# A change to a kernel

A Trainium2 kernel in raw Bass. Each change is traced through the code before it is run; then its result is given, and at the end why.

## The inputs

From the reference program:

~~~python
kernel_name = 'mk_vit_tower_d1_tok_img768_r4_e5d518'
~~~

The reference program's inputs, by name, type and shape:

~~~text
x: float32 [16, 2, 128, 128]
L0_tok_proj_w: float32 [192, 512]
L0_tok_proj_b: float32 [192]
L0_tok_pos_emb: float32 [1, 64, 192]
L0_attn_in_proj_w: float32 [768, 192]
L0_attn_conv_w: float32 [384, 1, 4]
L0_attn_conv_b: float32 [384]
L0_attn_x_proj_w: float32 [80, 384]
L0_attn_dt_proj_w: float32 [384, 48]
L0_attn_dt_proj_b: float32 [384]
L0_attn_A_log: float32 [384, 16]
L0_attn_D: float32 [384]
L0_attn_out_proj_w: float32 [192, 384]
L0_attn_alpha: float32 [384]
L0_attn_feature_gating: float32 [384]
L0_ffn_gate_w: float32 [8, 192]
L0_ffn_w1: float32 [8, 512, 192]
L0_ffn_w2: float32 [8, 192, 512]
L0_ffn_w3: float32 [8, 512, 192]
L0_ffn_ws1: float32 [512, 192]
L0_ffn_ws2: float32 [192, 512]
L0_ffn_ws3: float32 [512, 192]
~~~

## The kernel

This version passes the check below. Parts that the changes do not touch are left out, as marked.

~~~python
import numpy as np
import concourse.bass as bass
import concourse.mybir as mybir
from concourse.alu_op_type import AluOpType as ALU
from contextlib import ExitStack
F32 = mybir.dt.float32
F32R = mybir.dt.float32r
I32 = mybir.dt.int32
U32 = mybir.dt.uint32
ACT = mybir.ActivationFunctionType
AX = mybir.AxisListType
B, C_IN, IMG, PATCH = 16, 2, 128, 16
S = (IMG // PATCH) ** 2
D = 192
DA, DB = 128, D - 128
PD = C_IN * PATCH * PATCH
PK = PD // 128
T = B * S
TT = T // 128
G = 2
GT = T // G
GB = B // G
TPG = TT // G
I = 384
IC = I // 128
N = 16
R = 48
K = 4
NQ = 4
NB = N // NQ
PAIRS = TPG // 2
SLICES = NB * PAIRS
UNIT = 2 * NQ * 128
UNITS = G * IC * SLICES
ROW_B, ROW_C, XP = 64, 96, 112
SLOTS, DBUF = 4, 3
STAGED = 3
POOL_SLICES = 5
E = 8
HID = 512
HC = HID // 128
SLOT_TILES = (2 * T + E * 127) // 128
TILES = TT + SLOT_TILES
ROW = 2 * DA + 4
FIRST_EXPERT, WEIGHT, TOKEN = 2 * DA, 2 * DA + 1, 2 * DA + 3
EPS = 1e-5
PARAMS = K + 1 + 1 + N + 1 + 1 + 1
P_CW, P_CB, P_DTB, P_A, P_D, P_ALPHA, P_FG = 0, K, K + 1, K + 2, K + 2 + N, K + 3 + N, K + 4 + N
def program(nc, xT_d, projT_d, projb_d, pos_d, inT_d, par_d, xpT_d, dtT_d, outT_d, gateT_d, w13T_d, w2T_d, out_d):
    ctx = ExitStack()
    with ctx:
        def sb(name, shape, dt=F32):
            return ctx.enter_context(nc.sbuf_tensor(name, shape, dt))
        def sem(name):
            return ctx.enter_context(nc.semaphore(name))
        c_d = nc.dram_tensor("c_scratch", [G, NB, TPG, NQ, 128], F32).ap()
        rows_d = nc.dram_tensor("rows_scratch", [SLOT_TILES * 128, ROW], F32).ap()
# ... lines 58 to 78 left out
        LATE = 37376
# ... lines 80 to 103 left out
        ysb = place("ysb", [128, 2, D])
# ... lines 105 to 118 left out
        ident = sb("ident", [128, 128])
        ones = sb("ones", [128, 128])
        before = sb("before", [128, 128])
# ... lines 122 to 126 left out
        h0 = sb("h0", [128, TT, D])
        xn = sb("xn", [128, TT, ROW])
# ... lines 129 to 132 left out
        xnT = sb("xnT", [128, 2, T])
# ... lines 134 to 136 left out
        lg = place("lg", [128, TT, E + 2])
        sc = place("sc", [128, TT, E + 2])
        red = place("red", [128, 4, TT])
# ... lines 140 to 150 left out
        posf = place("posf", [128, 2, TT])
        pos_i = place("pos_i", [128, 2, TT], I32)
# ... lines 153 to 169 left out
        ps = ctx.enter_context(nc.psum_tensor("ps", [128, 8, 512], F32))
# ... lines 171 to 179 left out
        low_ok = sem("low_ok")
# ... lines 181 to 188 left out
        rstd_ok = sem("rstd_ok")
        xn_ok = sem("xn_ok")
        ends_ok = sem("ends_ok")
        xn_tr = sem("xn_tr")
        xnT_ok = sem("xnT_ok")
        in_mm = sem("in_mm")
        pads_ok = sem("pads_ok")
# ... lines 196 to 224 left out
        yT_ok = sem("yT_ok")
# ... lines 226 to 233 left out
        lg_ok = sem("lg_ok")
        top_ok = sem("top_ok")
# ... lines 236 to 239 left out
        pos_ok = sem("pos_ok")
# ... lines 241 to 244 left out
        x_high_ok = sem("x_high_ok")
# ... lines 246 to 251 left out
        hT_ok = sem("hT_ok")
        down_mm = sem("down_mm")
        ysb_ok = sem("ysb_ok")
        y_st = [sem(f"y_st{r}") for r in range(2)]
        info_ld = sem("info_ld")
        slots_ok = sem("slots_ok")
        token_ok = sem("token_ok")
# ... lines 259 to 261 left out
        def pair_bank(p):
            return ps[:, 2 * p + 1, 0:2 * D].rearrange("p (q d) -> p q d", q=2)
        def with_output_bank(t):
            return ps[:, FBANK, 0:D] if t < TPG else pair_bank((t - TPG) // 2)[:, t % 2, :]
        ORDER = [(0, 0), (0, 1), (0, 2), (1, 0), (1, 1), (1, 2), (0, 3), (0, 4), (0, 5), (1, 3), (1, 4), (1, 5)]
        PROJ_BANK = [4, 5, 6, 7, 4, 5, 5, 6, 7, 7, 7, 7]
        YBANK, FBANK = 6, 7
# ... lines 269 to 277 left out
        sum_v = out_d.rearrange("(s p) d -> s p d", p=128)
        HALVES = [(0, 0), (0, 1), (8, 0), (1, 0), (2, 0), (2, 1), (3, 0), (3, 1), (4, 1), (1, 1), (4, 0), (5, 0),
                  (5, 1), (6, 0), (6, 1), (7, 0), (7, 1), (8, 1)]
        IN_SCAN, BY_POOL = 2, 5
        ENDS = [v for v in range(len(HALVES)) if HALVES[v][1]]
        def converted_at(s):
            first = CONVERTED + 2 * (s - FIRST_STEP)
            return range(first, min(first + 2, len(HALVES)))
        def low_at(s):
            first = BY_POOL + 1 + 2 * (s - FIRST_STEP)
            return range(first, min(first + 2, len(HALVES)))
        def high_part(act, v):
            e, half = HALVES[v]
            act.wait_ge(raw_ld[v], 16 * (1 + half))
            if half == 0:
                act.activation(w13[:, e, 0, :], w13_raw[e][:, 0, :], ACT.Copy).then_inc(high_ok, 1)
                return
            slot = ENDS.index(v) % STAGED
            if ENDS.index(v) >= STAGED:
                act.wait_ge(low_ok, ENDS[ENDS.index(v) - STAGED] + 1)
            act.activation(ends_high[DB:, slot, :], w13_raw[e][DB:, 1, :], ACT.Copy)
            act.activation(w13[0:DB, e, 2, :], w13_raw[e][0:DB, 1, :], ACT.Copy).then_inc(high_ok, 1)
        def low_part(eng, v):
            e, half = HALVES[v]
            eng.wait_ge(high_ok, v + 1)
            wait(eng, low_ok, v)
            rows, high = (slice(DB, 128), ends_high[DB:, ENDS.index(v) % STAGED, :].bitcast(F32)) if half else (
                slice(0, 128), w13[:, e, 0, :].bitcast(F32))
            eng.tensor_tensor(w13[rows, e, 1 + half, :], w13_raw[e][rows, half, :], high,
                              ALU.subtract).then_inc(low_ok, 1)
        def wait(eng, signal, count):
            if not isinstance(count, int) or count > 0:
                eng.wait_ge(signal, count)
        def early_x(s):
            if s < 2:
                return ps[:, YBANK:FBANK + 1, 128 * s:128 * (s + 1)]
            return xnT[:, :, 128 * s:128 * (s + 1)]
        block = ctx.enter_context(nc.Block())
        FIRST_STEP, CONVERTED = 2, 10
        LOOP_START = TT + 5
        assert (TILES - 2 - LOOP_START) % 2 == 0
        def stage_loop(eng, parts, between):
            def step(s, r, ends):
                for lag, part in parts:
                    if not ends or 0 <= s + lag < TILES:
                        part(s + lag, (r + lag) % 2)
            for s in range(FIRST_STEP, LOOP_START):
                between(s)
                step(s, s % 2, True)
            with eng.Fori(0, (TILES - 2 - LOOP_START) // 2) as j:
                for s in range(LOOP_START, LOOP_START + 2):
                    step(j * 2 + s, s % 2, False)
            for s in range(TILES - 2, TILES + 1):
                step(s, s % 2, True)
        @block.sync
        def _(sp):
# ... lines 334 to 368 left out
            LAST = UNITS - SLICES
# ... lines 370 to 407 left out
            load_half(17)
            sp.wait_ge(cs_ok, UNITS - 2)
            for e in range(5, E + 1):
                load_w2(e)
            def load_rows(n, r):
                wait(sp, xs_tr, n - 1)
                sp.dma_start(xs[:, r, :], rows_v[n][:, 0:2 * DA]).then_inc(xs_ld[r], 16)
            def store_shared(n):
                sp.wait_ge(ysb_ok, n + 1)
                sp.dma_start(sum_v[n], ysb[:, n % 2, :]).then_inc(y_st[n % 2], 16)
            EARLY = TT // 2 + 1
            for n in range(EARLY):
                store_shared(n)
            sp.wait_ge(scat_st, 16 * 2 * TT)
            for n in range(2):
                load_rows(n, n)
            sp.dma_start(info[:, :, :], rows_v[:, :, 2 * DA:].rearrange("s p d -> p s d")).then_inc(info_ld, 16)
            for n in range(EARLY, TT - 1):
                store_shared(n)
            for n in range(2, 4):
                load_rows(n, n % 2)
            store_shared(TT - 1)
            load_rows(4, 0)
            with sp.Fori(0, (SLOT_TILES - 5) // 2) as j:
                for n in range(5, 7):
                    load_rows(j * 2 + n, n % 2)
            sp.wait_ge(sum_st, 16 * SLOT_TILES)
        def inverse_deviation(pool, chain, n):
            pool.wait_ge(aggr_ok, n + 1)
            sl = slice(TPG * (n % G), TPG * (n % G) + TPG)
            if n == G:
                pool.tensor_scalar(negmean[:, :], mv[:, sl, 0], -1.0, None, ALU.mult)
            chain(pool.tensor_scalar(veps[:, sl], mv[:, sl, 1], EPS, 1.0, ALU.add, ALU.mult))
            pool.tensor_tensor(rstd[:, sl], veps[:, sl], neghalf[:, :], ALU.pow).then_inc(rstd_ok, 1)
# ... lines 442 to 455 left out
        def _(pool):
            link = [0]
            def chain(ins):
                link[0] += 1
                ins.then_inc(pool_c, 1)
                pool.wait_ge(pool_c, link[0])
# ... lines 462 to 485 left out
            for n in range(UNITS):
# ... lines 487 to 493 left out
                if n == 42:
                    inverse_deviation(pool, chain, G)
            pool.wait_ge(cs_ok, UNITS)
            for v in range(IN_SCAN, BY_POOL):
                low_part(pool, v)
            pool.wait_ge(low_ok, BY_POOL)
            inverse_deviation(pool, chain, G + 1)
            pool.wait_ge(pos_ok, 1)
            for t in range(TT):
                for k in range(2):
                    pool.indirect_dma_start(
                        out=rows_d, out_offset=bass.IndirectOffsetOnAxis(ap=pos_i[:, k, t:t + 1], axis=0),
                        in_=xn[:, t, :], in_offset=None).then_inc(scat_st, 16)
            def add_result(n, s, r):
                pool.tensor_copy(token_r[:, r:r + 1], token[:, n]).then_inc(token_ok, 1)
                pool.wait_ge(ysb_ok, s + 1)
                wait(pool, sum_st, s * 16 + 16 * -TT)
                pool.wait_ge(token_ok, s + (1 - TT))
                pool.sem_inc(add_start, 1)
                pool.indirect_dma_start(
                    out=out_d, out_offset=bass.IndirectOffsetOnAxis(ap=token_r[:, r:r + 1], axis=0),
                    in_=ysb[:, r, :], in_offset=None, compute_op=ALU.add).then_inc(sum_st, 16)
            pool.wait_ge(slots_ok, 1)
            for r in range(2):
                pool.wait_ge(y_st[r], 16 * TT // 2)
            add_result(slice(0, 1), TT, 0)
            with pool.Fori(0, SLOT_TILES // 2) as j:
                for n in range(1, 3):
                    add_result(bass.ds(j * 2 + n, 1), j * 2 + (n + TT), n % 2)
        def transposed_to_sbuf(act, n):
            g = n % G
            act.wait_ge(xn_tr, n + 1)
            banks, end = ((2, 3), DB) if n < G else ((4 if n > G else YBANK, FBANK), 128)
            act.activation(xnT[:, 0, g * GT:(g + 1) * GT], ps[:, banks[0], :], ACT.Copy).then_inc(xnT_ok, 1)
            if n <= G:
                act.activation(xnT[0:end, 1, g * GT:(g + 1) * GT], ps[0:end, banks[1], :], ACT.Copy).then_inc(xnT_ok, 1)
            if n >= G:
                act.wait_ge(xnT_ok, 2 * (n + 1))
        @block.scalar
        def _(act):
            link = [0]
            def chain(ins):
                link[0] += 1
                ins.then_inc(act_c, 1)
                act.wait_ge(act_c, link[0])
# ... lines 539 to 610 left out
            def y_transposed(z):
                act.wait_ge(nsum_mm, SLICES * (z + 1))
                if z >= 2:
                    act.wait_ge(ysum_mm, z - 1)
                act.activation(yT(z), summed_banks(z), ACT.Copy).then_inc(yT_ok, 1)
# ... lines 616 to 681 left out
            for t in range(TPG):
                last = act.activation(xn[:, t, 0:D], xn[:, t, 0:D], ACT.Copy, scale=rstd[:, t:t + 1]).then_inc(xn_ok, 1)
            act.wait_ge(xn_ok, TPG * (G + 1))
            act.activation(xn[:, 0:TPG, D:2 * DA], xn[:, 0:TPG, DA:D], ACT.Copy).then_inc(ends_ok, 1)
            for v in (3, 4):
                high_part(act, v)
            transposed_to_sbuf(act, G)
            def x_high(s, r):
                wait(act, up_c, s - 1)
                if isinstance(s, int) and s < TT:
                    source = early_x(s)
                else:
                    act.wait_ge(xs_tr, s + (1 - TT))
                    source = ps[:, 4, 0:256].rearrange("p (k n) -> p k n", k=2)
                act.activation(xs_high[:, r, :, :], source, ACT.Copy).then_inc(x_high_ok, 1)
            def silu(s, r):
                act.wait_ge(up_a, s + 1)
                wait(act, hm_ok, s - 1)
                act.activation(sa[:, r, :], ps[:, r, :], ACT.Silu).then_inc(sa_ok, 1)
            def h_copy(s, r):
                act.wait_ge(hm_tr, s + 1)
                act.activation(hT[:, r, :, :], ps[:, 5, :].rearrange("p (c n) -> p c n", c=HC),
                               ACT.Copy).then_inc(hT_ok, 1)
            def between(s):
                for v in converted_at(s):
                    high_part(act, v)
            x_high(0, 0)
            x_high(1, 1)
            act.preload_act_table_set("silu_and_others")
            for v in (5, 6):
                high_part(act, v)
            act.wait_ge(dbu_mm, UNITS)
            y_transposed(G * IC - 1)
            high_part(act, 7)
            silu(0, 0)
            high_part(act, 8)
            x_high(2, 0)
            silu(1, 1)
            high_part(act, 9)
            h_copy(0, 0)
            transposed_to_sbuf(act, G + 1)
            x_high(3, 1)
            act.preload_act_table_set("natural_log_exp_and_others")
            act.wait_ge(lmax_ok, 1)
            act.activation(sc[:, :, :], lg[:, :, :], ACT.Exp).then_inc(lexp_ok, 1)
            silu(2, 0)
            h_copy(1, 1)
            stage_loop(act, [(1, silu), (2, x_high), (0, h_copy)], between)
        @block.vector
        def _(dve):
            link = [0]
            def chain(ins):
                link[0] += 1
                ins.then_inc(dve_c, 1)
                dve.wait_ge(dve_c, link[0])
# ... lines 737 to 755 left out
            def normed(n):
                dve.wait_ge(rstd_ok, n + 1)
                for t in range(TPG * (n % G), TPG * (n % G) + TPG):
                    dve.tensor_scalar(xn[:, t, 0:D], h0[:, t, :], mv[:, t, 0:1], rstd[:, t:t + 1],
                                      ALU.subtract, ALU.mult).then_inc(xn_ok, 1)
                if n >= G:
                    dve.wait_ge(xn_ok, TPG * (n + 1))
                    tiles = slice(TPG * (n % G), TPG * (n % G) + TPG)
                    dve.tensor_copy(xn[:, tiles, D:2 * DA], xn[:, tiles, DA:D]).then_inc(ends_ok, 1)
            dve.memset(hp[:, :, :, :, 0:K - 1].rearrange("p g i b s -> p (g i b) s"), 0.0).then_inc(pads_ok, 1)
            dve.wait_ge(ld_pos, 48)
            chain(dve.tensor_tensor(posb[:, :], posb[:, :], projb[:, :], ALU.add))
# ... lines 768 to 828 left out
            def gated_sum(z):
                g, i = z // IC, z % IC
                dve.wait_ge(ysum_mm, z + 1)
                dve.wait_ge(gate_ok, g + 1)
                dve.tensor_tensor(sg[:, g, i, :], ps[:, YBANK, :], sg[:, g, i, :], ALU.mult).then_inc(y_ok, 1)
# ... lines 834 to 859 left out
            def second_rows():
                for p in range(2):
                    pair_with_output(p)
                for t in range(TPG, TT):
                    dve.wait_ge(h1_ok, TPG + (t - TPG) // 2 + 1)
                    last = dve.bn_stats(stats[:, t, :], h0[:, t, :])
                chain(last)
                for t in range(TPG, TT):
                    last = dve.bn_aggr(mv[:, t, :], stats[:, t, :])
                last.then_inc(aggr_ok, 1)
            def read_logits(g):
                dve.wait_ge(lg_mm, g + 1)
                tiles = slice(TPG * g, TPG * (g + 1))
                dve.tensor_copy(lg[:, tiles, 0:E], ps[:, 4, 0:TPG * E].rearrange("p (t e) -> p t e", t=TPG)
                                ).then_inc(lg_ok, 1)
            def largest(g):
                dve.wait_ge(lg_ok, g + 1)
                for t in range(TPG * g, TPG * (g + 1)):
                    last = dve.max(m8[:, t, :], lg[:, t, 0:E])
                last.then_inc(top_ok, 1)
            def largest_at(g):
                dve.wait_ge(top_ok, g + 1)
                for t in range(TPG * g, TPG * (g + 1)):
                    last = dve.max_index(ix[:, t, :], m8[:, t, :], lg[:, t, 0:E])
                chain(last)
            def shifted_logits():
                chain(dve.tensor_copy(lg[:, :, E:E + 2], m8[:, :, 0:2]))
                dve.tensor_tensor(lg[:, :, :], lg[:, :, :], m8[:, :, 0:1].to_broadcast([128, TT, E + 2]),
                                  ALU.subtract).then_inc(lmax_ok, 1)
            def one_hots():
                chain(dve.tensor_copy(ixf[:, :, :], ix[:, :, 0:2].rearrange("p t k -> p k t")))
                chain(dve.tensor_tensor(
                    hot[:, :, :, :].rearrange("p k t e -> p (k t) e"),
                    iota[:, 0:E].unsqueeze(1).to_broadcast([128, 2 * TT, E]),
                    ixf[:, :, :].rearrange("p k t -> p (k t)").unsqueeze(2).to_broadcast([128, 2 * TT, E]),
                    ALU.is_equal))
                chain(dve.tensor_tensor(msum[:, :, 1:].rearrange("p e t -> p t e"), hot[:, 0, :, :], hot[:, 1, :, :],
                                        ALU.add))
                dve.tensor_tensor_scan(mcum[:, :, :].rearrange("p e t -> p (e t)"),
                                       same_expert[:, :, :].rearrange("p e t -> p (e t)"),
                                       msum[:, :, :].rearrange("p e t -> p (e t)"), 0.0,
                                       ALU.mult, ALU.add).then_inc(mcum_ok, 1)
            def token_weights():
                dve.wait_ge(lexp_ok, 1)
                chain(dve.tensor_reduce(red[:, 1, :], sc[:, :, 0:E], AX.X, ALU.add))
                chain(dve.reciprocal(red[:, 1, :], red[:, 1, :]))
                chain(dve.tensor_tensor(sc[:, :, E:E + 2], sc[:, :, E:E + 2],
                                        red[:, 1, :].unsqueeze(2).to_broadcast([128, TT, 2]), ALU.mult))
                chain(dve.tensor_tensor(red[:, 2, :], sc[:, :, E], sc[:, :, E + 1], ALU.add))
                chain(dve.tensor_scalar(red[:, 2, :], red[:, 2, :], 1e-20, None, ALU.add))
                chain(dve.reciprocal(red[:, 2, :], red[:, 2, :]))
                dve.wait_ge(ids_ok, 1)
                dve.tensor_copy(xn[:, :, FIRST_EXPERT], ixf[:, 0, :])
                chain(dve.tensor_tensor(xn[:, :, WEIGHT:WEIGHT + 2], sc[:, :, E:E + 2],
                                        red[:, 2, :].unsqueeze(2).to_broadcast([128, TT, 2]), ALU.mult))
            def tile_counts():
                dve.wait_ge(rank_mm, 1)
                ranks = ps[:, 4, 0:E * (TT + 1)].rearrange("p (e t) -> p e t", e=E)
                dve.tensor_copy(rank[:, :, :], ranks[:, :, 0:TT].rearrange("p e t -> p t e"))
                chain(dve.tensor_copy(cnt[:, :], ranks[:, :, TT]))
                gt_v = gt[:, :].rearrange("p (e k) -> p e k", k=TT)
                chain(dve.tensor_tensor(gt_v, cnt[:, :].unsqueeze(2).to_broadcast([128, E, TT]),
                                        steps[:, :].unsqueeze(1).to_broadcast([128, E, TT]), ALU.is_gt))
                chain(dve.tensor_reduce(ntile[:, :], gt_v, AX.X, ALU.add))
                chain(dve.tensor_tensor_scan(tend[:, :], ones[:, 0:E], ntile[:, :], 0.0, ALU.mult, ALU.add))
                chain(dve.tensor_tensor(base[:, :], tend[:, :], ntile[:, :], ALU.subtract))
            def slots():
                chain(dve.tensor_scalar(base[:, :], base[:, :], 128.0, None, ALU.mult))
                chain(dve.tensor_tensor(rank[:, :, :], rank[:, :, :],
                                        base[:, :].unsqueeze(1).to_broadcast([128, TT, E]), ALU.add))
                for k in range(2):
                    last = dve.tensor_tensor(hot[:, k, :, :], hot[:, k, :, :], rank[:, :, :], ALU.mult)
                chain(last)
                chain(dve.tensor_reduce(posf[:, :, :], hot[:, :, :, :], AX.X, ALU.add))
                dve.tensor_copy(pos_i[:, :, :], posf[:, :, :]).then_inc(pos_ok, 1)
            def tile_experts():
                chain(dve.tensor_tensor(tcmp[:, :, :], iota[:, :].unsqueeze(2).to_broadcast([128, SLOT_TILES, E]),
                                        tend[:, :].unsqueeze(1).to_broadcast([128, SLOT_TILES, E]), ALU.is_ge))
                chain(dve.tensor_reduce(tef[:, :], tcmp[:, :, :], AX.X, ALU.add))
                chain(dve.tensor_scalar(tef[:, :], tef[:, :], float(E - 1), None, ALU.min))
                dve.tensor_copy(te[:, :], tef[:, :]).then_inc(te_ok, 1)
            def slot_weights():
                dve.wait_ge(info_ld, 16)
                dve.tensor_copy(token[:, :], info[:, :, TOKEN - 2 * DA])
                for k, same in enumerate((ALU.is_equal, ALU.not_equal)):
                    last = dve.tensor_tensor(chosen[:, k, :], info[:, :, FIRST_EXPERT - 2 * DA], tef[:, :], same)
                chain(last)
                for k in range(2):
                    last = dve.tensor_tensor(chosen[:, k, :], chosen[:, k, :], info[:, :, WEIGHT + k - 2 * DA],
                                             ALU.mult)
                chain(last)
                dve.tensor_tensor(weight[:, :], chosen[:, 0, :], chosen[:, 1, :], ALU.add).then_inc(slots_ok, 1)
                dve.wait_ge(slots_ok, 1)
                for r in range(2):
                    dve.wait_ge(y_st[r], 16 * TT // 2)
            def x_low(s, r):
                dve.wait_ge(x_high_ok, s + 1)
                if isinstance(s, int) and s < TT:
                    source = early_x(s)
                else:
                    source = ps[:, 4, 0:256].rearrange("p (k n) -> p k n", k=2)
                dve.tensor_tensor(xs_low[:, r, :, :], source, xs_high[:, r, :, :].bitcast(F32),
                                  ALU.subtract).then_inc(x_low_ok, 1)
            def gated(s, r):
                dve.wait_ge(up_c, s + 1)
                dve.wait_ge(sa_ok, s + 1)
                dve.tensor_tensor(hm[:, r, :], ps[:, 2 + r, :], sa[:, r, :], ALU.mult).then_inc(hm_ok, 1)
            def result(s, r):
                dve.wait_ge(down_mm, s + 1)
                if isinstance(s, int) and s < TT:
                    wait(dve, y_st[r], 16 * (s // 2))
                    dve.tensor_tensor(ysb[:, r, :], ps[:, 6 + r, 0:D], h0[:, s, :], ALU.add).then_inc(ysb_ok, 1)
                    return
                if not isinstance(s, int) or s >= TT + 2:
                    dve.wait_ge(sum_st, s * 16 + -16 * (TT + 1))
                n = slice(s - TT, s - TT + 1) if isinstance(s, int) else bass.ds(s + -TT, 1)
                dve.tensor_tensor(ysb[:, r, :], ps[:, 6 + r, 0:D], weight[:, n].to_broadcast([128, D]),
                                  ALU.mult).then_inc(ysb_ok, 1)
            def between(s):
                if s == FIRST_STEP + 1:
                    tile_experts()
                if s == TT + 1:
                    slot_weights()
                for v in low_at(s):
                    low_part(dve, v)
            read_logits(0)
            dve.wait_ge(cs_ok, UNITS - 1)
            dve.wait_ge(x_high_ok, 2)
            x_low(0, 0)
            x_low(1, 1)
            largest(0)
            largest_at(0)
            gated_sum(G * IC - 1)
            second_rows()
            gated(0, 0)
            x_low(2, 0)
            normed(G + 1)
            dve.wait_ge(xn_tr, G + 2)
            dve.tensor_copy(xnT[:, 1, GT:T], ps[:, FBANK, :]).then_inc(xnT_ok, 1)
            gated(1, 1)
            low_part(dve, BY_POOL)
            read_logits(1)
            largest(1)
            dve.wait_ge(top_ok, G)
            largest_at(1)
            shifted_logits()
            one_hots()
            token_weights()
            tile_counts()
            slots()
            x_low(3, 1)
            result(0, 0)
            gated(2, 0)
            stage_loop(dve, [(1, gated), (2, x_low), (-1, result)], between)
        @block.tensor
        def _(pe):
            def transposes(n):
                g = n % G
                if n < G:
                    banks, end = (2, 3), DB
                else:
                    banks, end = (4 if n > G else YBANK, FBANK), 128
                if n == 1:
                    pe.wait_ge(xnT_ok, 2)
                if n == G:
                    pe.wait_ge(y_ok, G * IC - 1)
                if n == G + 1:
                    pe.wait_ge(lg_ok, 1)
                for q in range(TPG):
                    pe.wait_ge(xn_ok, TPG * n + q + 1)
                    pe.transpose(ps[:, banks[0], 128 * q:128 * (q + 1)], xn[:, TPG * g + q, 0:DA], ident[:, :])
                if n >= G:
                    pe.wait_ge(ends_ok, n - G + 1)
                for q in range(TPG):
                    last = pe.transpose(ps[0:end, banks[1], 128 * q:128 * (q + 1)], xn[:, TPG * g + q, DA:DA + end],
                                        ident[:, :])
                last.then_inc(xn_tr, 1)
            pe.wait_ge(ld_proj, 16)
            for t in range(TT):
# ... lines 1039 to 1049 left out
            PROJ_FREE = {4: 1, 5: 2, 6: 6, 7: 3, 8: 4, 10: 10, 11: 11}
# ... lines 1051 to 1136 left out
            def summed(n):
                z, s = n // SLICES, n % SLICES
                pe.wait_ge(cs_ok, n + 1)
                if s == 0:
                    if z >= 2:
                        pe.wait_ge(yT_ok, z - 1)
                    else:
                        pe.wait_ge(uT_ok, 1) if z == 0 else pe.wait_ge(hidden_ok, 2 * IC + 1)
                for q in range(2):
                    t = 2 * (s % PAIRS) + q
                    for c in range(NQ):
                        at_state = (q * NQ + c) * 128
                        last = pe.matmul(summed_banks(z)[:, 128 * t:128 * (t + 1)],
                                         states[:, n % SLOTS, at_state:at_state + 128], ident[:, :],
                                         start=(s == 0 and q == 0 and c == 0), stop=True, is_transpose=True,
                                         skip_group_check=True)
                last.then_inc(nsum_mm, 1)
            def skip(z):
                g, i = z // IC, z % IC
                if z:
                    pe.wait_ge(y_ok, z)
                else:
                    pe.wait_ge(hidden_ok, 2 * IC + 2)
                if z == G * IC - 1:
                    pe.wait_ge(x_low_ok, 2)
                pe.matmul(ps[:, YBANK, :], diagD[:, i, :], hid[g][:, i, :], start=True, stop=True)
            def sum_after_skip(z):
                pe.wait_ge(yT_ok, z + 1)
                for q in range(TPG):
                    last = pe.matmul(ps[:, YBANK, 128 * q:128 * (q + 1)], yT(z)[:, 128 * q:128 * (q + 1)], ident[:, :],
                                     start=False, stop=True, is_transpose=True, skip_group_check=True)
                last.then_inc(ysum_mm, 1)
# ... lines 1169 to 1178 left out
            def pair_output(p, chunks):
                pe.wait_ge(y_ok, IC + chunks[-1] + 1)
                pe.wait_ge(scan_ok, UNITS - 1 + p)
                for q in range(2):
                    t = 2 * p + q
                    for i in chunks:
                        last = pe.matmul(with_output_bank(TPG + t), sg[:, 1, i, 128 * t:128 * (t + 1)], outT[:, i, :],
                                         start=(q == 0 and i == 0), stop=True, skip_group_check=True)
                if chunks[-1] == IC - 1:
                    last.then_inc(op_mm, 1)
            LAG = SLOTS - 1
# ... lines 1190 to 1210 left out
                    skip(n // SLICES - 1)
                    sum_after_skip(n // SLICES - 1)
            def logits(g):
                pe.wait_ge(xnT_ok, 2 * (G + g + 1))
                for t in range(TPG * g, TPG * (g + 1)):
                    o = ps[:, 4, (t - TPG * g) * E:(t - TPG * g + 1) * E]
                    pe.matmul(o, xnT[:, 0, 128 * t:128 * (t + 1)], gateTa[:, :], start=True, stop=False)
                    last = pe.matmul(o, xnT[0:DB, 1, 128 * t:128 * (t + 1)], gateTb[:, :], start=False, stop=True)
                last.then_inc(lg_mm, 1)
# ... lines 1220 to 1226 left out
            def expert(weights, s):
                if isinstance(s, int) and s < TT:
                    return weights[:, 0]
                n = slice(s - TT, s - TT + 1) if isinstance(s, int) else bass.ds(s + -TT, 1)
                return weights[:, 1:E + 1][:, pe.value_load(te[0:1, n], min_val=0, max_val=E - 1)]
# ... lines 1232 to 1241 left out
            def up_first(s, r, we):
                pe.wait_ge(x_low_ok, s + 1)
                wait(pe, hm_ok, s - 1)
                up_half(s, r, we, 0).then_inc(up_a, 1)
            def up_second(s, r, we):
                up_half(s, r, we, 1).then_inc(up_c, 1)
            def up(s, r):
                we = expert(w13, s)
                up_first(s, r, we)
                up_second(s, r, we)
            def h_transposes(s, r):
                pe.wait_ge(hm_ok, s + 1)
                wait(pe, hT_ok, s)
                for c in range(HC):
                    last = pe.transpose(ps[:, 5, 128 * c:128 * (c + 1)], hm[:, r, 128 * c:128 * (c + 1)], ident[:, :])
                last.then_inc(hm_tr, 1)
            def down(s, r):
                we = expert(w2, s)
                pe.wait_ge(hT_ok, s + 1)
                if isinstance(s, int) and s == 1:
                    pe.wait_ge(xnT_ok, 2 * (G + 2))
                wait(pe, ysb_ok, s - 1)
                for c in range(HC):
                    last = pe.matmul(ps[:, 6 + r, 0:D], hT[:, r, c, :], we[:, c * D:(c + 1) * D],
                                     start=(c == 0), stop=(c == HC - 1))
                last.then_inc(down_mm, 1)
            def ranks():
                pe.wait_ge(mcum_ok, 1)
                pe.wait_ge(consts_ok, 3)
                o = ps[:, 4, 0:E * (TT + 1)]
                pe.matmul(o, ones[:, :], mcum[:, :, :].rearrange("p e t -> p (e t)"), start=True, stop=True)
                pe.matmul(o.rearrange("p (e t) -> p e t", e=E)[:, :, 0:TT], before[:, :], msum[:, :, 1:],
                          start=False, stop=True, skip_group_check=True).then_inc(rank_mm, 1)
            def between(s):
                if s == TT - 1:
                    pe.wait_ge(te_ok, 1)
                    pe.wait_ge(ld_w2, 16 * E)
                    pe.wait_ge(low_ok, len(HALVES))
            shared = w13[:, 0]
            transposes(G)
            summed(UNITS - 3)
            logits(0)
            pair_output(0, range(IC - 1))
            summed(UNITS - 2)
            pair_output(1, range(IC - 1))
            skip(G * IC - 1)
            summed(UNITS - 1)
            sum_after_skip(G * IC - 1)
            pe.wait_ge(ld_w2s, 16)
            pe.wait_ge(low_ok, IN_SCAN)
            up_first(0, 0, shared)
            for p in range(2):
                pair_output(p, range(IC - 1, IC))
            up_second(0, 0, shared)
            pe.wait_ge(h1_ok, TPG + 2)
            up(1, 1)
            h_transposes(0, 0)
            transposes(G + 1)
            down(0, 0)
            logits(1)
            up_first(2, 0, shared)
            h_transposes(1, 1)
            ranks()
            up_second(2, 0, shared)
            stage_loop(pe, [(1, up), (2, x_transposes), (0, h_transposes), (-1, down)], between)
_ARRAYS = ("xT", "projT", "projb", "pos", "inT", "params", "xpT", "dtT", "outT", "gateT", "w13T", "w2T")
def kernel(x, L0_tok_proj_w, L0_tok_proj_b, L0_tok_pos_emb, L0_attn_in_proj_w, L0_attn_conv_w, L0_attn_conv_b,
           L0_attn_x_proj_w, L0_attn_dt_proj_w, L0_attn_dt_proj_b, L0_attn_A_log, L0_attn_D, L0_attn_out_proj_w,
           L0_attn_alpha, L0_attn_feature_gating, L0_ffn_gate_w, L0_ffn_w1, L0_ffn_w2, L0_ffn_w3,
           L0_ffn_ws1, L0_ffn_ws2, L0_ffn_ws3):
    import concourse.bacc as bacc
    from concourse.bass_utils import run_bass_kernel_spmd
    a = np.asarray
    col = lambda v: a(v).reshape(I, 1)
    side = IMG // PATCH
    w1 = np.concatenate([a(L0_ffn_ws1)[None], a(L0_ffn_w1)]).transpose(0, 2, 1)
    w3 = np.concatenate([a(L0_ffn_ws3)[None], a(L0_ffn_w3)]).transpose(0, 2, 1)
    xp = a(L0_attn_x_proj_w)
    laid = {
        "xT": (a(x).reshape(B, C_IN, side, PATCH, side, PATCH).transpose(0, 1, 2, 4, 3, 5)
               .reshape(T, PD).T),
        "projT": a(L0_tok_proj_w).T,
        "projb": a(L0_tok_proj_b),
        "pos": a(L0_tok_pos_emb)[0],
        "inT": a(L0_attn_in_proj_w).T,
        "params": np.concatenate([a(L0_attn_conv_w)[:, 0], col(L0_attn_conv_b), col(L0_attn_dt_proj_b),
                                  a(L0_attn_A_log), col(L0_attn_D), col(L0_attn_alpha),
                                  col(L0_attn_feature_gating)], axis=1),
        "xpT": np.concatenate([xp[0:R], np.zeros((ROW_B - R, I)), xp[R:R + N], np.zeros((ROW_C - ROW_B - N, I)),
                               xp[R + N:]]).astype(np.float32).T,
        "dtT": a(L0_attn_dt_proj_w).T,
        "outT": a(L0_attn_out_proj_w).T,
        "gateT": a(L0_ffn_gate_w).T,
        "w13T": np.concatenate([w1, w3], axis=2),
        "w2T": np.concatenate([a(L0_ffn_ws2)[None], a(L0_ffn_w2)]).transpose(0, 2, 1),
    }
    laid = {n: np.ascontiguousarray(v) for n, v in laid.items()}
    nc = bacc.Bacc("TRN2", target_bir_lowering=False, num_devices=1)
    args = [nc.dram_tensor("in_" + n, laid[n].shape, F32, kind="ExternalInput").ap() for n in _ARRAYS]
    out = nc.dram_tensor("out", (T + 128, D), F32, kind="ExternalOutput").ap()
    program(nc, *args, out)
    r = run_bass_kernel_spmd(nc, [{"in_" + n: v for n, v in laid.items()}], core_ids=[0])
    return r.results[0]["out"][0:T].reshape(B, S, D)
~~~

## The check

Each version is built for the chip and then run in the instruction-level simulator with its race detector on. The run must end, and the outputs must be finite and agree with the reference within bounds. A version can fail by a data race, a semaphore race, a deadlock, NaN or inf, wrong values, a read of memory that it has not written, or a refusal by the build. The simulator fills memory that was never written with NaN and refuses most reads of bytes that still belong to an earlier tile. The race detector takes semaphore waits and drains, with what follows from them, as order. Queue order serves between TensorE's matmuls and transposes, except in the row-tile case below; on another engine it does not order a compute instruction's write after an earlier compute instruction's read, whatever the distance. It also counts as data races, when nothing orders them, two engines on one PSUM bank and 32-partition quadrant, reads included; two matmuls from different row tiles of one tiling mode into one bank and quadrant; and two Pool instructions in which different Q7 cores both read or both write the same 16 partitions, the cores being counted from each operand's start partition. A wait on an engine's compute instruction covers its earlier compute instructions. Most reads of SBUF or PSUM bytes last written under another tensor's name are refused, padding included.

## Change 1, to the kernel above

~~~diff
--- before.py
+++ after.py
@@ -189,6 +189,7 @@
         rstd_ok = sem("rstd_ok")
         xn_ok = sem("xn_ok")
         ends_ok = sem("ends_ok")
+        tail_x = [sem(f"tail_x{p}") for p in range(2)]
         xn_tr = sem("xn_tr")
         xnT_ok = sem("xnT_ok")
         in_mm = sem("in_mm")
@@ -252,7 +253,7 @@
         hT_ok = sem("hT_ok")
         down_mm = sem("down_mm")
         ysb_ok = sem("ysb_ok")
-        y_st = [sem(f"y_st{r}") for r in range(2)]
+        y_st = sem("y_st")
         info_ld = sem("info_ld")
         slots_ok = sem("slots_ok")
         token_ok = sem("token_ok")
@@ -284,7 +285,7 @@
             first = CONVERTED + 2 * (s - FIRST_STEP)
             return range(first, min(first + 2, len(HALVES)))
         def low_at(s):
-            first = BY_POOL + 1 + 2 * (s - FIRST_STEP)
+            first = BY_POOL + 2 + 2 * (s - FIRST_STEP)
             return range(first, min(first + 2, len(HALVES)))
         def high_part(act, v):
             e, half = HALVES[v]
@@ -308,12 +309,17 @@
         def wait(eng, signal, count):
             if not isinstance(count, int) or count > 0:
                 eng.wait_ge(signal, count)
+        def pair_x_bank(p):
+            return FBANK if p else 4
+        def pair_x(p):
+            return (xnT[:, :, GT + 256 * p:GT + 256 * (p + 1)],
+                    ps[:, pair_x_bank(p), :].rearrange("p (k n) -> p k n", k=2))
         def early_x(s):
             if s < 2:
                 return ps[:, YBANK:FBANK + 1, 128 * s:128 * (s + 1)]
             return xnT[:, :, 128 * s:128 * (s + 1)]
         block = ctx.enter_context(nc.Block())
-        FIRST_STEP, CONVERTED = 2, 10
+        FIRST_STEP, CONVERTED = 1, 10
         LOOP_START = TT + 5
         assert (TILES - 2 - LOOP_START) % 2 == 0
         def stage_loop(eng, parts, between):
@@ -412,22 +418,19 @@
             def load_rows(n, r):
                 wait(sp, xs_tr, n - 1)
                 sp.dma_start(xs[:, r, :], rows_v[n][:, 0:2 * DA]).then_inc(xs_ld[r], 16)
-            def store_shared(n):
-                sp.wait_ge(ysb_ok, n + 1)
-                sp.dma_start(sum_v[n], ysb[:, n % 2, :]).then_inc(y_st[n % 2], 16)
-            EARLY = TT // 2 + 1
-            for n in range(EARLY):
-                store_shared(n)
+            def store_shared(first, end):
+                sp.wait_ge(ysb_ok, end)
+                sp.dma_start(sum_v[first:end].rearrange("s p d -> p s d"), h0[:, first:end, :]).then_inc(y_st, 16)
+            EARLY = TT - 2
             sp.wait_ge(scat_st, 16 * 2 * TT)
             for n in range(2):
                 load_rows(n, n)
             sp.dma_start(info[:, :, :], rows_v[:, :, 2 * DA:].rearrange("s p d -> p s d")).then_inc(info_ld, 16)
-            for n in range(EARLY, TT - 1):
-                store_shared(n)
-            for n in range(2, 4):
+            store_shared(0, EARLY)
+            load_rows(2, 0)
+            store_shared(EARLY, TT)
+            for n in range(3, 5):
                 load_rows(n, n % 2)
-            store_shared(TT - 1)
-            load_rows(4, 0)
             with sp.Fori(0, (SLOT_TILES - 5) // 2) as j:
                 for n in range(5, 7):
                     load_rows(j * 2 + n, n % 2)
@@ -498,6 +501,9 @@
                 low_part(pool, v)
             pool.wait_ge(low_ok, BY_POOL)
             inverse_deviation(pool, chain, G + 1)
+            pool.wait_ge(xn_ok, TPG * (G + 2))
+            low_part(pool, BY_POOL + 1)
+            pool.wait_ge(low_ok, BY_POOL + 2)
             pool.wait_ge(pos_ok, 1)
             for t in range(TT):
                 for k in range(2):
@@ -514,8 +520,7 @@
                     out=out_d, out_offset=bass.IndirectOffsetOnAxis(ap=token_r[:, r:r + 1], axis=0),
                     in_=ysb[:, r, :], in_offset=None, compute_op=ALU.add).then_inc(sum_st, 16)
             pool.wait_ge(slots_ok, 1)
-            for r in range(2):
-                pool.wait_ge(y_st[r], 16 * TT // 2)
+            pool.wait_ge(y_st, 16 * 2)
             add_result(slice(0, 1), TT, 0)
             with pool.Fori(0, SLOT_TILES // 2) as j:
                 for n in range(1, 3):
@@ -523,10 +528,9 @@
         def transposed_to_sbuf(act, n):
             g = n % G
             act.wait_ge(xn_tr, n + 1)
-            banks, end = ((2, 3), DB) if n < G else ((4 if n > G else YBANK, FBANK), 128)
+            banks, end = ((2, 3), DB) if n < G else ((YBANK, FBANK), 128)
             act.activation(xnT[:, 0, g * GT:(g + 1) * GT], ps[:, banks[0], :], ACT.Copy).then_inc(xnT_ok, 1)
-            if n <= G:
-                act.activation(xnT[0:end, 1, g * GT:(g + 1) * GT], ps[0:end, banks[1], :], ACT.Copy).then_inc(xnT_ok, 1)
+            act.activation(xnT[0:end, 1, g * GT:(g + 1) * GT], ps[0:end, banks[1], :], ACT.Copy).then_inc(xnT_ok, 1)
             if n >= G:
                 act.wait_ge(xnT_ok, 2 * (n + 1))
         @block.scalar
@@ -685,7 +689,8 @@
             act.activation(xn[:, 0:TPG, D:2 * DA], xn[:, 0:TPG, DA:D], ACT.Copy).then_inc(ends_ok, 1)
             for v in (3, 4):
                 high_part(act, v)
-            transposed_to_sbuf(act, G)
+            act.preload_act_table_set("silu_and_others")
+            high_part(act, 5)
             def x_high(s, r):
                 wait(act, up_c, s - 1)
                 if isinstance(s, int) and s < TT:
@@ -705,27 +710,27 @@
             def between(s):
                 for v in converted_at(s):
                     high_part(act, v)
+            act.wait_ge(xn_tr, G + 1)
             x_high(0, 0)
             x_high(1, 1)
-            act.preload_act_table_set("silu_and_others")
-            for v in (5, 6):
-                high_part(act, v)
+            transposed_to_sbuf(act, G)
+            high_part(act, 6)
             act.wait_ge(dbu_mm, UNITS)
             y_transposed(G * IC - 1)
-            high_part(act, 7)
+            for v in (7, 8):
+                high_part(act, v)
             silu(0, 0)
-            high_part(act, 8)
-            x_high(2, 0)
-            silu(1, 1)
+            act.wait_ge(xn_tr, G + 2)
+            out, x = pair_x(0)
+            act.activation(out, x, ACT.Copy).then_inc(tail_x[0], 1)
             high_part(act, 9)
-            h_copy(0, 0)
-            transposed_to_sbuf(act, G + 1)
-            x_high(3, 1)
             act.preload_act_table_set("natural_log_exp_and_others")
             act.wait_ge(lmax_ok, 1)
             act.activation(sc[:, :, :], lg[:, :, :], ACT.Exp).then_inc(lexp_ok, 1)
-            silu(2, 0)
-            h_copy(1, 1)
+            x_high(2, 0)
+            silu(1, 1)
+            act.wait_ge(tail_x[1], 1)
+            h_copy(0, 0)
             stage_loop(act, [(1, silu), (2, x_high), (0, h_copy)], between)
         @block.vector
         def _(dve):
@@ -758,10 +763,9 @@
                 for t in range(TPG * (n % G), TPG * (n % G) + TPG):
                     dve.tensor_scalar(xn[:, t, 0:D], h0[:, t, :], mv[:, t, 0:1], rstd[:, t:t + 1],
                                       ALU.subtract, ALU.mult).then_inc(xn_ok, 1)
-                if n >= G:
-                    dve.wait_ge(xn_ok, TPG * (n + 1))
-                    tiles = slice(TPG * (n % G), TPG * (n % G) + TPG)
-                    dve.tensor_copy(xn[:, tiles, D:2 * DA], xn[:, tiles, DA:D]).then_inc(ends_ok, 1)
+                    if n >= G and t % 2:
+                        dve.wait_ge(xn_ok, TPG * n + t % TPG + 1)
+                        dve.tensor_copy(xn[:, t - 1:t + 1, D:2 * DA], xn[:, t - 1:t + 1, DA:D]).then_inc(ends_ok, 1)
             dve.memset(hp[:, :, :, :, 0:K - 1].rearrange("p g i b s -> p (g i b) s"), 0.0).then_inc(pads_ok, 1)
             dve.wait_ge(ld_pos, 48)
             chain(dve.tensor_tensor(posb[:, :], posb[:, :], projb[:, :], ALU.add))
@@ -870,7 +874,7 @@
             def read_logits(g):
                 dve.wait_ge(lg_mm, g + 1)
                 tiles = slice(TPG * g, TPG * (g + 1))
-                dve.tensor_copy(lg[:, tiles, 0:E], ps[:, 4, 0:TPG * E].rearrange("p (t e) -> p t e", t=TPG)
+                dve.tensor_copy(lg[:, tiles, 0:E], ps[:, 5 - g, 0:TPG * E].rearrange("p (t e) -> p t e", t=TPG)
                                 ).then_inc(lg_ok, 1)
             def largest(g):
                 dve.wait_ge(lg_ok, g + 1)
@@ -902,16 +906,13 @@
             def token_weights():
                 dve.wait_ge(lexp_ok, 1)
                 chain(dve.tensor_reduce(red[:, 1, :], sc[:, :, 0:E], AX.X, ALU.add))
-                chain(dve.reciprocal(red[:, 1, :], red[:, 1, :]))
-                chain(dve.tensor_tensor(sc[:, :, E:E + 2], sc[:, :, E:E + 2],
-                                        red[:, 1, :].unsqueeze(2).to_broadcast([128, TT, 2]), ALU.mult))
-                chain(dve.tensor_tensor(red[:, 2, :], sc[:, :, E], sc[:, :, E + 1], ALU.add))
-                chain(dve.tensor_scalar(red[:, 2, :], red[:, 2, :], 1e-20, None, ALU.add))
+                chain(dve.scalar_tensor_tensor(red[:, 2, :], red[:, 1, :], 1e-20, sc[:, :, E], ALU.mult, ALU.add))
+                chain(dve.tensor_tensor(red[:, 2, :], red[:, 2, :], sc[:, :, E + 1], ALU.add))
                 chain(dve.reciprocal(red[:, 2, :], red[:, 2, :]))
                 dve.wait_ge(ids_ok, 1)
                 dve.tensor_copy(xn[:, :, FIRST_EXPERT], ixf[:, 0, :])
-                chain(dve.tensor_tensor(xn[:, :, WEIGHT:WEIGHT + 2], sc[:, :, E:E + 2],
-                                        red[:, 2, :].unsqueeze(2).to_broadcast([128, TT, 2]), ALU.mult))
+                dve.tensor_tensor(xn[:, :, WEIGHT:WEIGHT + 2], sc[:, :, E:E + 2],
+                                  red[:, 2, :].unsqueeze(2).to_broadcast([128, TT, 2]), ALU.mult).then_inc(pos_ok, 1)
             def tile_counts():
                 dve.wait_ge(rank_mm, 1)
                 ranks = ps[:, 4, 0:E * (TT + 1)].rearrange("p (e t) -> p e t", e=E)
@@ -931,7 +932,7 @@
                     last = dve.tensor_tensor(hot[:, k, :, :], hot[:, k, :, :], rank[:, :, :], ALU.mult)
                 chain(last)
                 chain(dve.tensor_reduce(posf[:, :, :], hot[:, :, :, :], AX.X, ALU.add))
-                dve.tensor_copy(pos_i[:, :, :], posf[:, :, :]).then_inc(pos_ok, 1)
+                chain(dve.tensor_copy(pos_i[:, :, :], posf[:, :, :]))
             def tile_experts():
                 chain(dve.tensor_tensor(tcmp[:, :, :], iota[:, :].unsqueeze(2).to_broadcast([128, SLOT_TILES, E]),
                                         tend[:, :].unsqueeze(1).to_broadcast([128, SLOT_TILES, E]), ALU.is_ge))
@@ -950,8 +951,6 @@
                 chain(last)
                 dve.tensor_tensor(weight[:, :], chosen[:, 0, :], chosen[:, 1, :], ALU.add).then_inc(slots_ok, 1)
                 dve.wait_ge(slots_ok, 1)
-                for r in range(2):
-                    dve.wait_ge(y_st[r], 16 * TT // 2)
             def x_low(s, r):
                 dve.wait_ge(x_high_ok, s + 1)
                 if isinstance(s, int) and s < TT:
@@ -967,8 +966,7 @@
             def result(s, r):
                 dve.wait_ge(down_mm, s + 1)
                 if isinstance(s, int) and s < TT:
-                    wait(dve, y_st[r], 16 * (s // 2))
-                    dve.tensor_tensor(ysb[:, r, :], ps[:, 6 + r, 0:D], h0[:, s, :], ALU.add).then_inc(ysb_ok, 1)
+                    dve.tensor_tensor(h0[:, s, :], ps[:, 6 + r, 0:D], h0[:, s, :], ALU.add).then_inc(ysb_ok, 1)
                     return
                 if not isinstance(s, int) or s >= TT + 2:
                     dve.wait_ge(sum_st, s * 16 + -16 * (TT + 1))
@@ -976,63 +974,66 @@
                 dve.tensor_tensor(ysb[:, r, :], ps[:, 6 + r, 0:D], weight[:, n].to_broadcast([128, D]),
                                   ALU.mult).then_inc(ysb_ok, 1)
             def between(s):
-                if s == FIRST_STEP + 1:
+                if s == 2:
                     tile_experts()
                 if s == TT + 1:
                     slot_weights()
                 for v in low_at(s):
                     low_part(dve, v)
-            read_logits(0)
             dve.wait_ge(cs_ok, UNITS - 1)
-            dve.wait_ge(x_high_ok, 2)
+            dve.wait_ge(xnT_ok, 2 * (G + 1))
             x_low(0, 0)
             x_low(1, 1)
+            gated_sum(G * IC - 1)
+            second_rows()
+            low_part(dve, BY_POOL)
+            normed(G + 1)
+            dve.wait_ge(xn_tr, G + 3)
+            out, x = pair_x(1)
+            dve.tensor_copy(out, x).then_inc(tail_x[1], 1)
+            read_logits(0)
             largest(0)
             largest_at(0)
-            gated_sum(G * IC - 1)
-            second_rows()
-            gated(0, 0)
-            x_low(2, 0)
-            normed(G + 1)
-            dve.wait_ge(xn_tr, G + 2)
-            dve.tensor_copy(xnT[:, 1, GT:T], ps[:, FBANK, :]).then_inc(xnT_ok, 1)
-            gated(1, 1)
-            low_part(dve, BY_POOL)
             read_logits(1)
             largest(1)
-            dve.wait_ge(top_ok, G)
             largest_at(1)
             shifted_logits()
             one_hots()
-            token_weights()
+            gated(0, 0)
             tile_counts()
             slots()
-            x_low(3, 1)
-            result(0, 0)
-            gated(2, 0)
+            token_weights()
+            x_low(2, 0)
+            gated(1, 1)
             stage_loop(dve, [(1, gated), (2, x_low), (-1, result)], between)
         @block.tensor
         def _(pe):
             def transposes(n):
                 g = n % G
-                if n < G:
-                    banks, end = (2, 3), DB
-                else:
-                    banks, end = (4 if n > G else YBANK, FBANK), 128
+                banks, end = ((2, 3), DB) if n < G else ((YBANK, FBANK), 128)
                 if n == 1:
                     pe.wait_ge(xnT_ok, 2)
                 if n == G:
                     pe.wait_ge(y_ok, G * IC - 1)
-                if n == G + 1:
-                    pe.wait_ge(lg_ok, 1)
                 for q in range(TPG):
                     pe.wait_ge(xn_ok, TPG * n + q + 1)
                     pe.transpose(ps[:, banks[0], 128 * q:128 * (q + 1)], xn[:, TPG * g + q, 0:DA], ident[:, :])
                 if n >= G:
-                    pe.wait_ge(ends_ok, n - G + 1)
+                    pe.wait_ge(ends_ok, 1)
                 for q in range(TPG):
-                    last = pe.transpose(ps[0:end, banks[1], 128 * q:128 * (q + 1)], xn[:, TPG * g + q, DA:DA + end],
-                                        ident[:, :])
+                    last = pe.transpose(ps[0:end, banks[1], 128 * q:128 * (q + 1)],
+                                        xn[:, TPG * g + q, DA:DA + end], ident[:, :])
+                last.then_inc(xn_tr, 1)
+            def last_transposes(p):
+                out = ps[:, pair_x_bank(p), :].rearrange("p (k q n) -> p k q n", k=2, q=2)
+                for q in range(2):
+                    t = TPG + 2 * p + q
+                    pe.wait_ge(xn_ok, G * TPG + t + 1)
+                    pe.transpose(out[:, 0, q, :], xn[:, t, 0:DA], ident[:, :])
+                pe.wait_ge(ends_ok, p + 2)
+                for q in range(2):
+                    t = TPG + 2 * p + q
+                    last = pe.transpose(out[:, 1, q, :], xn[:, t, DA:2 * DA], ident[:, :])
                 last.then_inc(xn_tr, 1)
             pe.wait_ge(ld_proj, 16)
             for t in range(TT):
@@ -1211,9 +1212,13 @@
                     skip(n // SLICES - 1)
                     sum_after_skip(n // SLICES - 1)
             def logits(g):
-                pe.wait_ge(xnT_ok, 2 * (G + g + 1))
+                if g == 0:
+                    pe.wait_ge(xnT_ok, 2 * (G + 1))
+                    pe.wait_ge(yT_ok, G * IC)
                 for t in range(TPG * g, TPG * (g + 1)):
-                    o = ps[:, 4, (t - TPG * g) * E:(t - TPG * g + 1) * E]
+                    if g and t % 2 == 0:
+                        pe.wait_ge(tail_x[(t - TPG) // 2], 1)
+                    o = ps[:, 5 - g, (t - TPG * g) * E:(t - TPG * g + 1) * E]
                     pe.matmul(o, xnT[:, 0, 128 * t:128 * (t + 1)], gateTa[:, :], start=True, stop=False)
                     last = pe.matmul(o, xnT[0:DB, 1, 128 * t:128 * (t + 1)], gateTb[:, :], start=False, stop=True)
                 last.then_inc(lg_mm, 1)
@@ -1258,8 +1263,6 @@
             def down(s, r):
                 we = expert(w2, s)
                 pe.wait_ge(hT_ok, s + 1)
-                if isinstance(s, int) and s == 1:
-                    pe.wait_ge(xnT_ok, 2 * (G + 2))
                 wait(pe, ysb_ok, s - 1)
                 for c in range(HC):
                     last = pe.matmul(ps[:, 6 + r, 0:D], hT[:, r, c, :], we[:, c * D:(c + 1) * D],
@@ -1280,29 +1283,28 @@
             shared = w13[:, 0]
             transposes(G)
             summed(UNITS - 3)
-            logits(0)
+            summed(UNITS - 2)
             pair_output(0, range(IC - 1))
-            summed(UNITS - 2)
+            summed(UNITS - 1)
+            skip(G * IC - 1)
+            sum_after_skip(G * IC - 1)
             pair_output(1, range(IC - 1))
-            skip(G * IC - 1)
-            summed(UNITS - 1)
-            sum_after_skip(G * IC - 1)
+            for p in range(2):
+                pair_output(p, range(IC - 1, IC))
             pe.wait_ge(ld_w2s, 16)
             pe.wait_ge(low_ok, IN_SCAN)
             up_first(0, 0, shared)
+            logits(0)
             for p in range(2):
-                pair_output(p, range(IC - 1, IC))
+                last_transposes(p)
+            logits(1)
             up_second(0, 0, shared)
             pe.wait_ge(h1_ok, TPG + 2)
-            up(1, 1)
+            up_first(1, 1, shared)
+            ranks()
+            up_second(1, 1, shared)
+            pe.wait_ge(lg_ok, 1)
             h_transposes(0, 0)
-            transposes(G + 1)
-            down(0, 0)
-            logits(1)
-            up_first(2, 0, shared)
-            h_transposes(1, 1)
-            ranks()
-            up_second(2, 0, shared)
             stage_loop(pe, [(1, up), (2, x_transposes), (0, h_transposes), (-1, down)], between)
 _ARRAYS = ("xT", "projT", "projb", "pos", "inT", "params", "xpT", "dtT", "outT", "gateT", "w13T", "w2T")
 def kernel(x, L0_tok_proj_w, L0_tok_proj_b, L0_tok_pos_emb, L0_attn_in_proj_w, L0_attn_conv_w, L0_attn_conv_b,
~~~

### Trace

1. The hunks, in order.
   - Semaphores `tail_x[0..1]` are added, and `y_st` becomes a single semaphore.
   - `low_at` starts at `BY_POOL + 2`, `FIRST_STEP` becomes 1, and `pair_x` maps pair p to bank 4 or 7 and to xnT columns 512+256p.
   - SP: the shared rows are stored from `h0` in two DMAs (tiles 0..5, then 6..7), and row loads 2..4 are re-ordered.
   - Pool: it takes low part 6 and waits for `y_st` 32.
   - ACT: x_high 0 and 1 come before `transposed_to_sbuf(G)`. ACT copies pair 0 and `silu`, `Exp` and `h_copy` are re-ordered.
   - DVE: `normed` duplicates ends per pair, pair 1 is copied, and logits g come from bank 5-g. The weight arithmetic changes, `pos_ok` moves to `token_weights`, and `result` writes `h0` in place.
   - PE: `last_transposes` is added, `logits` gets new waits and banks, the wait in `down` is removed, and the tail order changes.

2. Constants: TT=8, TPG=4, UNITS=48, SLOT_TILES=3064//128=23, TILES=31, LOOP_START=13, and 31-2-13=16 is even. Steps 1..12 are unrolled. At s=1 the calls are up(2), x_transposes(3), h_transposes(1) and down(0). The heads issue up 0 and 1, h_transposes(0), silu 0 and 1, x_high 0..2, x_low 0..2, gated 0 and 1, and h_copy(0). At s=1 ACT issues silu(2), x_high(3) and h_copy(1), while DVE issues gated(2), x_low(3) and result(0). No index is missing or doubled. `x_transposes` is left out; it was already called for shared tiles 4..7.

3. Weight halves. ENDS=[1,5,7,8,9,12,14,16,17].
   - ACT converts 3,4,5,6,7,8,9, then 10,11 at s=1, up to 16,17 at s=4.
   - Low parts: Pool takes 2,3,4, DVE 5, Pool 6, then DVE 7,8 at s=1, 9,10 at s=2, and so on to 17 at s=6. PE asks for 18 at s=7.
   - `high_part(8)` waits for low_ok 2. `high_part(9)` waits for 6, given by DVE's part 5, which needs only high_ok 6 and Pool's three. Part 12 (s=2) waits for 8, given at s=1. Part 17 (s=4) waits for 13, given at s=3.
   - No cycle forms. Each `low_part` waits for its predecessor, so the increments are ordered.

4. Can the head deadlock?
   - PE `transposes(G)` gives xn_tr 3. ACT does x_high 0 and 1 and then both copies (xnT_ok 6). DVE waits for 6 and does x_low 0 and 1. PE `skip(5)` waits for x_low_ok 2.
   - ACT `y_transposed(5)` needs nsum_mm 48, issued before PE's yT_ok wait. DVE `gated_sum(5)` gives y_ok 6, the last pair outputs follow, and `second_rows` gives aggr_ok 4. Pool gives rstd_ok 4 and `normed(G+1)` runs.
   - PE then has up_first(0), logits(0) and the last transposes. ACT silu(0) needs only up_a 1. This drains.

5. Banks 6 and 7 at the start: could ACT and DVE read together? DVE waits `xnT_ok, 2 * (G + 1)`, behind all four ACT reads. PE rewrites bank 6 only after x_low_ok 2.

6. Bank 5 for `logits(0)` and bank 4 for `last_transposes(0)` had earlier users in left-out lines. PE has waited yT_ok 6 from ACT and y_ok 6 from DVE by then. A wait on an engine's compute instruction covers its earlier compute instructions, so prior readers on both engines are behind. Pool has no PSUM access (the Trainium skill, "PSUM — Partial Sum Buffer").

7. Pair counts.
   - `G * TPG + t + 1` gives 13, 14 for p=0 and 15, 16 for p=1. xn_ok stands at 12 after group G.
   - In `normed`, at t=5 the wait is 12+1+1=14 and ends_ok becomes 2. At t=7 the wait is 16 and ends_ok becomes 3. PE waits for p+2.
   - xn_tr becomes 4 and then 5. ACT waits for G+2=4 and DVE for G+3=5. ACT's ends_ok 1 precedes DVE's through xnT_ok.
   - The `(k q n)` output of 512 columns read as `(k n)` with n=256 matches xnT 512:768 and 768:1024.

8. `logits(1)` writes bank 4, which holds pair 0. At t=4 it waits `tail_x[0]`, the completion of ACT's only read. At t=6 it waits `tail_x[1]`, so xnT is present and bank 7 has been read. Each tile is a closed start/stop group, so clearing the bank's bits leaves finished data intact, as the Trainium skill's "PSUM — Partial Sum Buffer" states. `ranks` rewrites bank 4 after mcum_ok, behind `read_logits(1)`. `h_transposes(0)` rewrites bank 5 after lg_ok 1. down(1) on bank 7 is behind the tail_x[1] wait, which replaces the removed one.

9. Does ACT read its own xnT pair unordered? x_high(4) waits up_c 3. PE issued up(2) after waiting `tail_x[0]`, so the copy is ordered. x_high(6) has ACT's explicit `tail_x[1]` wait. DVE's x_low(6) reads its own copy behind PE's wait and a later x_high_ok.
   The xs buffers: x_high(2) waits up_c 1, which covers up(0)'s reads and, through x_low_ok, DVE's read.
   Whether `xs_high` overlays an ACT buffer is decided in left-out lines. The new xn_tr 3 wait still covers ACT up to ends_ok 1, and the intervening ACT work touches live weight buffers.

10. Weights: the old value is (e/S)/((e1+e2)/S+1e-20). The new one is e/(1e-20·S+e1+e2), which is identical algebraically. red[1] holds S, and the operands are all [128,8]. `chain` orders every dependent pair. The next reader of pos_i is Pool: `chain(dve.tensor_copy(pos_i...))` completes before the `pos_ok` instruction, and the FIRST_EXPERT copy is an earlier DVE instruction. Exp needs lmax_ok only. ACT reaches it after high_part(9), so `token_weights` is satisfied.

11. Middle of the head: DVE gated(0) needs up_c 1, which follows logits(1). `tile_counts` needs rank_mm. PE reaches `ranks` after h1_ok 6 and x_low_ok 2. DVE x_low(2) needs x_high(2), which is after Exp and needs up_c 1. gated(1) needs up_c 2, before PE's h_transposes(0). PE up(2) then gets x_low_ok 3. gated(2) waits up_c 3, behind h_transposes(0), so hm slot 0 is free.

12. In-place `h0`: could a write meet an earlier read? Tiles 4..7 are read by `normed`, behind DVE's own xn_ok waits. Tiles 0..3 are normalised before xn_ok 12, which PE waits for before down_mm 1. The stats reads are chained. SP reads 0..5 after ysb_ok 6 and 6..7 after 8. No later code writes those tiles.

13. SP order. x_transposes(10) is in PE step 8, before down(7). Its load n=2 waits for `store_shared(0, 6)`, and ysb_ok 6 needs down(5), in step 6. Load 3 serves tile 11 at step 9 and follows ysb_ok 8 from down(7), in step 8. Had load 2 followed the second store, a cycle would exist; it does not.

14. `y_st` is shared by two DMAs, and partial counts can mix ("DMA: Bandwidth & Descriptors" in the Trainium skill). The only wait is for the full total, 32, so no mixture meets it. ysb is first written by result(8) at s=9, after `slot_weights`. result(10) waits sum_st 16, which frees slot 0. The removed DVE waits guarded only stores that no longer exist.

15. Pool low part 6 is half 0 on all 128 partitions, inputs ordered by high_ok 7. Pool's xn_ok 16 wait follows its own rstd_ok, so it is no cycle. The scatters read xn with ends ordered through PE and DVE.

16. No fault is found. The riskiest new access is the logits write into bank 4 over pair 0, closed by `pe.wait_ge(tail_x[(t - TPG) // 2], 1)`. Next is the SP order, closed by `load_rows(2, 0)` standing between the two stores. Left-out overlays are the remaining doubt. The forecast is a pass.

Verdict before the run: it passes the check (chance of passing: 86 in 100).

### Result

The version passed the check. It also gave the right result on a Trainium2 chip.

## Why change 1 passed

A near version deadlocked:

~~~text
DeadlockException: Deadlock detected!
simulate(): machine quiescent with 8 timeline(s) still parked — deadlock:
  Core 0: ACT waits for PE, PE waits for SP, SP waits for DVE, DVE waits for ACT.
  The program has branches, so an instruction said to be still to come may never run.
  Core 0: ACT is stuck at I-1063 (Activation, kernel.py:703): xs_tr (Sem201) is 0 and must be >= 1. PE I-2961 (Matmult, kernel.py:1236) would add 1, but comes 2 instructions after I-2959, where PE is stuck; 8 more instructions would add to it.
[cut]
~~~

From that version to this one (the hunks that bear on the fault; 3 others are left out):

~~~diff
--- before.py
+++ after.py
@@ -419,18 +419,17 @@
                 wait(sp, xs_tr, n - 1)
                 sp.dma_start(xs[:, r, :], rows_v[n][:, 0:2 * DA]).then_inc(xs_ld[r], 16)
-            def store_shared(n):
-                sp.wait_ge(ysb_ok, n + 1)
-                sp.dma_start(sum_v[n], ysb[:, n % 2, :]).then_inc(y_st[n % 2], 16)
+            def store_shared(first, end):
+                sp.wait_ge(ysb_ok, end)
+                sp.dma_start(sum_v[first:end].rearrange("s p d -> p s d"), h0[:, first:end, :]).then_inc(y_st, 16)
             EARLY = TT - 2
-            for n in range(EARLY):
-                store_shared(n)
             sp.wait_ge(scat_st, 16 * 2 * TT)
             for n in range(2):
                 load_rows(n, n)
             sp.dma_start(info[:, :, :], rows_v[:, :, 2 * DA:].rearrange("s p d -> p s d")).then_inc(info_ld, 16)
-            for n in range(EARLY, TT):
-                store_shared(n)
-                load_rows(n - EARLY + 2, n % 2)
-            load_rows(4, 0)
+            store_shared(0, EARLY)
+            load_rows(2, 0)
+            store_shared(EARLY, TT)
+            for n in range(3, 5):
+                load_rows(n, n % 2)
             with sp.Fori(0, (SLOT_TILES - 5) // 2) as j:
                 for n in range(5, 7):
@@ -971,6 +967,5 @@
                 dve.wait_ge(down_mm, s + 1)
                 if isinstance(s, int) and s < TT:
-                    wait(dve, y_st[r], 16 * (s // 2))
-                    dve.tensor_tensor(ysb[:, r, :], ps[:, 6 + r, 0:D], h0[:, s, :], ALU.add).then_inc(ysb_ok, 1)
+                    dve.tensor_tensor(h0[:, s, :], ps[:, 6 + r, 0:D], h0[:, s, :], ALU.add).then_inc(ysb_ok, 1)
                     return
                 if not isinstance(s, int) or s >= TT + 2:
~~~

The fragile place is SP's order around the shared stores. On PE, step 6 issues `up(7)`, `x_transposes(8)`, `h_transposes(6)`, `down(5)`. Tile 8 needs row load 0, while `ysb_ok` 6 needs `down(5)`.

The near version ran six `store_shared(n)` before `load_rows(0, 0)`. The sixth waits for `ysb_ok` 6. That closes the printed cycle:
- ACT sits in `x_high(8)`, where `xs_tr` must be 1.
- PE waits for SP, likely on load 0 inside the left-out `x_transposes`.
- SP waits for DVE's `result(5)`.
- DVE waits for ACT, likely in `x_low(8)`, which is issued before `result(5)`.

The kernel before the change had `EARLY = TT // 2 + 1`, so five stores. `ysb_ok` 5 comes from `result(4)`, after `down(4)` in step 5, before tile 8 is needed.

The passing version issues loads 0 and 1 after only the `scat_st` wait, then `store_shared(0, EARLY)`. The stores may come that late because `result` now writes `h0[:, s, :]`. It no longer waits for a two-slot `ysb` to be stored. `load_rows(2, 0)` stands before `store_shared(EARLY, TT)`, so tile 10 in step 8 does not wait for `down(7)`, issued later in that step.

The rule comes from the code's issue order and the message: a queue blocked at a wait issues nothing behind it.

The trace in hindsight. The forecast was right. Step 13 decided it: it placed `down(5)` in step 6 and `x_transposes(10)` before `down(7)` in step 8, and named the cycle that a later load 2 would make. It did not spell out loads 0 and 1 standing ahead of the first store, which is the order the near version broke. Steps 2, 6, 9 and 13 lean partly on left-out lines: `x_transposes`, the earlier users of banks 4 and 5, and the placing of `xs_high`. The simulator pass settles these bank and overlay doubts for the checker, and the chip gave the right result.

To carry over. When stores and loads are re-ordered on one DMA-issuing queue beside a staged loop, find for each load the consumer's step. Check that no wait ahead of that load needs work that the consumer's engine issues after it.
